# A change to a kernel

A Trainium2 kernel in raw Bass. Each change is traced through the code before it is run; then its result is given, and at the end why.

## The inputs

From the reference program:

~~~python
kernel_name = 'mk_seq_preln_d2_jaxref_r8_bd11f4'
~~~

The reference program's inputs, by name, type and shape:

~~~text
L0_attn_x: float32 [4, 256, 256]
L0_attn_Wqkv: float32 [256, 384]
L0_attn_bqkv: float32 [384]
L0_attn_Wout: float32 [256, 256]
L0_attn_bout: float32 [256]
L0_ffn_gate_w: float32 [32, 256]
L0_ffn_Wg: float32 [32, 256, 96]
L0_ffn_Wu: float32 [32, 256, 96]
L0_ffn_Wd: float32 [32, 96, 256]
L0_ffn_cWg: float32 [16, 256, 128]
L0_ffn_cWu: float32 [16, 256, 128]
L0_ffn_cWd: float32 [16, 128, 256]
L1_attn_w_in: float32 [256, 256]
L1_attn_b_in: float32 [256]
L1_attn_fm_in_w: float32 [1024, 256]
L1_attn_fm_conv_w: float32 [512, 4]
L1_attn_fm_conv_b: float32 [512]
L1_attn_fm_xproj_w: float32 [160, 512]
L1_attn_fm_dt_w: float32 [512, 128]
L1_attn_fm_dt_b: float32 [512]
L1_attn_fm_A_log: float32 [512, 16]
L1_attn_fm_D: float32 [512]
L1_attn_fm_out_w: float32 [256, 512]
L1_attn_bm_in_w: float32 [1024, 256]
L1_attn_bm_conv_w: float32 [512, 4]
L1_attn_bm_conv_b: float32 [512]
L1_attn_bm_xproj_w: float32 [160, 512]
L1_attn_bm_dt_w: float32 [512, 128]
L1_attn_bm_dt_b: float32 [512]
L1_attn_bm_A_log: float32 [512, 16]
L1_attn_bm_D: float32 [512]
L1_attn_bm_out_w: float32 [256, 512]
L1_attn_ln_g: float32 [256]
L1_attn_ln_b: float32 [256]
L1_attn_w_out: float32 [256, 256]
L1_attn_b_out: float32 [256]
L1_ffn_lut: float32 [16]
L1_ffn_gate_idx: int32 [688, 256]
L1_ffn_up_idx: int32 [688, 256]
L1_ffn_down_idx: int32 [256, 688]
~~~

## The kernel

This version passes the check below. Parts that the changes do not touch are left out, as marked.

~~~python
from contextlib import ExitStack
import numpy as np
import concourse.bass as bass
from concourse import mybir
ALU = mybir.AluOpType
ACT = mybir.ActivationFunctionType
AX = mybir.AxisListType
F32 = mybir.dt.float32
F32R = mybir.dt.float32r
U32 = mybir.dt.uint32
I32 = mybir.dt.int32
P = 128
D = 256
KC = D // P
NSEQ, SEQ = 4, 256
T = NSEQ * SEQ
NB = T // P
HALF = 512
NH = T // HALF
# ... lines 20 to 25 left out
NEXP, TOPK, INTER = 32, 4, 96
NCH, CINTER = 16, 128
SMALL = 0.05
EB = NEXP * INTER // P
MOE_IT = 8
MOE_K = 5
MOE_WN = 2 * KC * P + D
ESLOT = [0, 1, 0, 1, 2]
# ... lines 34 to 40 left out
FB = [(m * P, min(P, FI - m * P)) for m in range((FI + P - 1) // P)]
LUT = 16
FM, UP = FB[-1][0], P // 2
BW = UP + FB[-1][1]
LUTW = KC * (2 * FM + BW) + len(FB) * D
LCH = 865
assert MOE_K * LCH >= LUTW and 2 * MOE_IT == LUT
START = 5
class Core:
    def __init__(self, nc, ctx):
        self.nc, self.ctx, self.used, self.at, self.size = nc, ctx, [], {}, {}
    def sem(self, name):
        self.used.append(self.nc.alloc_semaphore(name=name))
        return self.used[-1]
    def counters(self, prefix, names, by):
        found = [self.sem(prefix + n) for n in names.split()]
# ... lines 57 to 65 left out
    def sb(self, ctx, name, shape, dt=F32):
        made = ctx.enter_context(self.nc.sbuf_tensor(name, shape, dt))
        self.size[made.name] = 4 * int(np.prod(shape[1:]))
        self.at[made.name] = self.nc.sbuf_base - self.size[made.name]
        return made
# ... lines 71 to 82 left out
def constants(c, g):
    nc = c.nc
    s_set, s_const = c.sem("s_set"), c.sem("s_const")
    with nc.Block() as block:
        @block.gpsimd
        def _(e):
            e.memset(g.ident[:, :], 0.0).then_inc(s_set, 1)
# ... lines 90 to 92 left out
            e.affine_select(out=g.ident[:, :], in_=g.ident[:, :], compare_op=ALU.not_equal, fill=1.0,
                            base=0, pattern=[[-1, P]], channel_multiplier=1).then_inc(s_const, 1)
            e.wait_ge(s_const, 2)
def layernorm(c, g, name, src, feat, loads=None, beside=None, xn=None, table=None):
    nc = c.nc
    sem = lambda n: c.sem(f"{name}_{n}")
    s_stat, s_aggr, s_var, s_sd, s_r, s_xn, s_tp, s_ev = map(sem, "stat aggr var sd r xn tp ev".split())
    with ExitStack() as ctx:
# ... lines 101 to 106 left out
        with nc.Block() as block:
# ... lines 108 to 139 left out
            def _(e):
# ... lines 141 to 145 left out
                e.activation(feat[:, 0, :], ps[:, 0, :], ACT.Copy).then_inc(s_ev, 1)
            @block.tensor
            def _(e):
                for k in range(KC):
                    for n in range(NB):
                        e.wait_ge(s_xn, n + 1)
                        e.transpose(ps[:, k, n * P:(n + 1) * P], xn[:, n, k * P:(k + 1) * P],
                                    g.ident[:, :]).then_inc(s_tp, 1)
def attention(c, g, wt, beside):
    nc = c.nc
    sem = c.sem
    s_k, s_q, s_v, s_kh, s_kl, s_qh, s_ql, s_z, s_se, s_ma, s_pk, s_ea, s_ed, s_xb = map(
        sem, [f"at_{n}" for n in "k q v kh kl qh ql z se ma pk ea ed xb".split()])
    s_vz, s_bn = c.sem("at_vz"), c.sem("at_bn")
# ... lines 160 to 166 left out
    with ExitStack() as ctx:
# ... lines 168 to 189 left out
        pieces = [("k", p, h) if j is None else ("q", p, h, j) for h in range(NH)
                  for j in [None] + list(range(HJ)) for p in range(PAIRS)]
        FIRST = len(pieces) // NH
# ... lines 193 to 202 left out
        def half(h):
            return slice(h * HALF, (h + 1) * HALF)
        def unit(b, i, lag):
            back, u = divmod(i - lag, U)
            n = b * U + (i - lag)
            return (n, u, b + back) if not isinstance(b, int) or 0 <= n < NSEQ * U else None
# ... lines 209 to 213 left out
        def all_steps(e, step):
            for i in range(U):
                step(0, i)
            with e.Fori(1, NSEQ) as b:
# ... lines 218 to 221 left out
        with nc.Block() as block:
# ... lines 223 to 226 left out
            def _(e):
# ... lines 228 to 231 left out
                for part in range(2):
                    for again in range(2):
                        to = selk[:, part, :, :].rearrange("p r (a s d) -> p r a s d", a=2, s=4)
                        e.tensor_copy(to[:, :, :, 2 * part + again, :], g.ident[0:KV, 0:KV].rearrange(
                            "p (r a d) -> p r a d", a=2, d=HD)).then_inc(s_se, 1)
                for part in range(2):
                    for again in range(2):
                        to = selq[:, part, :, :].rearrange("p r (a s d) -> p r a s d", a=2, s=4)
                        e.tensor_copy(to[:, :, :, 2 * again + part, :], g.ident[:, :].rearrange(
                            "p (r a d) -> p r a d", a=2, d=HD)).then_inc(s_se, 1)
                e.wait_ge(wt.at_in, wt.at_n)
                e.tensor_tensor(g.x[:, :, :], g.x[:, :, :],
                                wt.bout[:, :].unsqueeze(1).broadcast_to([P, NB, D]), ALU.add).then_inc(s_xb, 1)
                e.wait_ge(s_vz, 1)
                def copy_queries(n, u, s):
                    qb, j = divmod(u, HJ)
                    if j == 0:
                        if isinstance(n, int):
# ... lines 250 to 254 left out
                def copy_values(n, u, s):
                    if u == 0:
                        if isinstance(n, int):
# ... lines 258 to 262 left out
                def normalise(n, u, s):
                    e.wait_ge(s_ri, START + n + 1)
                    e.tensor_tensor(prob[:, u % NP, :, :], prob[:, u % NP, :, :],
                                    ri[:, u, :].unsqueeze(2).broadcast_to([P, GROUPS, SEQ]), ALU.mult
# ... lines 267 to 276 left out
            def _(e):
                def copied(t):
                    e.wait_ge(s_ed if t % 2 else s_ea, t // 2 + 1)
                def rows(ps, w):
                    for h in range(NH):
                        for k in range(KC):
                            mm = e.matmul(ps[:, half(h)], w[:, k, :], g.feat[:, k, half(h)], start=k == 0,
                                          stop=k == KC - 1)
                    return mm
                def pack(t):
# ... lines 287 to 289 left out
                    if what == "v":
                        e.wait_ge(s_v, 1)
                        for n in range(NB):
                            mm = e.transpose(at[:, n * KV:(n + 1) * KV], vT[KV:P, n * P:(n + 1) * P],
                                             g.ident[KV:P, KV:P])
                    elif what == "k":
                        _, p, h = pieces[t]
                        e.matmul(at, selk[:, 0, p, :], kh[:, half(h)], start=True, stop=False)
                        mm = e.matmul(at, selk[:, 1, p, :], kl[:, half(h)], start=False, stop=True)
                    else:
# ... lines 300 to 303 left out
                        e.matmul(at, selq[:, 0, r, :], qh[:, i, half(h)], start=True, stop=False)
                        mm = e.matmul(at, selq[:, 1, r, :], ql[:, i, half(h)], start=False, stop=True)
# ... lines 306 to 323 left out
                def turn(n, u, s):
# ... lines 325 to 328 left out
                    for kb in range(QB):
                        for gg in range(GROUPS):
                            mm = e.transpose(tps[:, kb, gg, :], prob[:, u % NP, gg, kb * P:(kb + 1) * P],
                                             g.ident[:, :])
# ... lines 333 to 357 left out
                def step(b, i):
                    if at := unit(b, i, SCORES):
                        scores(*at)
                    if isinstance(b, int) and b == 0:
# ... lines 362 to 376 left out
            def _(e):
                def unpack(t):
# ... lines 379 to 382 left out
                    if what == "k":
                        _, p, h = pieces[t]
                        for a in range(2):
                            i = e.tensor_scalar(kk[:, p, a, half(h)], at, only[:, a:a + 1], None, ALU.mult)
                        i.then_inc(s_ed, 1)
                    else:
                        _, p, h, j = pieces[t]
                        e.tensor_copy(qs[:, p, j, half(h)], at).then_inc(s_ed, 1)
# ... lines 391 to 420 left out
                def step(b, i):
                    if at := unit(b, i, SCORES):
                        maximum(*at)
                    for t in PER_STEP[i] if isinstance(b, int) and b == 0 and i < len(PER_STEP) else ():
                        unpack(t)
                    if at := unit(b, i, NORMAL):
                        inverse(*at)
                    if at := unit(b, i, TURN):
                        copy_out(*at)
                    if at := block_end(b, i, RESIDUAL):
                        residual(*at)
                all_steps(e, step)
            @block.scalar
            def _(e):
                def unpack(t):
                    what, at = pieces[t][0], BANKS[bank[t]]
                    if t % 2:
                        return
                    e.wait_ge(s_pk, t + 1)
                    if what == "k":
                        _, p, h = pieces[t]
                        for a in range(2):
                            i = e.activation(kk[:, p, a, half(h)], at, ACT.Copy, scale=only[:, a:a + 1])
                        i.then_inc(s_ea, 1)
                    elif what == "v":
                        e.activation(v[:, :, :], at.rearrange("p (n w) -> p n w", n=NB), ACT.Copy).then_inc(s_ea, 1)
                    else:
                        _, p, h, j = pieces[t]
                        e.activation(qs[:, p, j, half(h)], at, ACT.Copy).then_inc(s_ea, 1)
                e.preload_act_table_set("exp_and_others")
                e.wait_ge(s_k, 1)
                e.activation(kh[:, :], kps, ACT.Identity, bias=wt.bkv[0:KV, 0:1]).then_inc(s_kh, 1)
                e.wait_ge(s_kl, 1)
                e.activation(vT[KV:P, :], kvps[KV:P, :], ACT.Identity, bias=wt.bkv[KV:P, 0:1]).then_inc(s_v, 1)
                for i in range(KC):
                    e.wait_ge(s_q, i + 1)
                    e.activation(qh[:, i, :], qps[i], ACT.Identity, bias=wt.bq[:, i:i + 1]).then_inc(s_qh, 1)
                e.wait_ge(s_ma, 4)
                for t in range(FIRST):
                    unpack(t)
                def second_copy(n, u, s):
                    if u % 2:
                        e.wait_ge(s_pt, START + n + 1)
                        e.wait_ge(s_pv, START + n - 1)
                        e.activation(pT[:, u % 2, 1, :, :], tps[:, 1, :, :], ACT.Copy).then_inc(s_pa, 1)
                def exps(n, u, s):
                    e.wait_ge(s_mx, START + n + 1)
                    e.wait_ge(s_pt, START + n - (START - 1))
                    for gg in range(GROUPS):
                        a = e.activation(prob[:, u % NP, gg, :], sps[:, u % 2, gg, :], ACT.Exp,
                                         bias=mx[:, u, gg:gg + 1],
                                         accum_out=rs[:, u, gg:gg + 1])
                    a.then_inc(s_ex, 1)
                def heads_out(q, qb):
                    e.wait_ge(s_pv, START + (q + 1) * HJ)
                    e.wait_ge(s_op, START + q - 1)
                    e.activation(oT[:, qb, :, :].rearrange("p k t -> p (k t)"), ops[:, :],
                                 ACT.Copy).then_inc(s_oe, 1)
                def step(b, i):
                    for t in PER_STEP[i] if isinstance(b, int) and b == 0 and i < len(PER_STEP) else ():
                        unpack(t)
                    if at := unit(b, i, TURN):
                        second_copy(*at)
                    if at := unit(b, i, SCORES):
                        exps(*at)
                    if at := block_end(b, i, VALUES):
                        heads_out(*at)
                all_steps(e, step)
HIGH = 3.0e38
def experts(c, g, dram, wt, ctx):
    nc, sem = c.nc, c.sem
# ... lines 492 to 498 stand in the diff
    s_ye, s_yv, s_yt, s_yx, s_lf = map(sem, [f"ex_{n}" for n in "ye yv yt yx lf".split()])
    s_g, s_u, s_d = c.counters("ex_", "g u d", nc.tensor)
    s_wl, s_tc, s_a, s_le2, s_al = c.counters("ex_", "wl tc a le al", nc.vector)
    s_wh, s_si, s_ah = c.counters("ex_", "wh si ah", nc.scalar)
    s_la, = c.counters("ex_", "la", nc.gpsimd)
    K, LAST = MOE_K, MOE_IT * MOE_K
    ZA, ZW = ESLOT[-1], MOE_K - 1
    xh, xl = (c.sb(ctx, n, [P, KC, T], F32R) for n in ("xh", "xl"))
    wr = c.sb(ctx, "wr", [P, MOE_K, MOE_WN])
    wh, wl = (c.sb(ctx, n, [P, MOE_K, MOE_WN], F32R) for n in ("wh", "wl"))
# ... lines 509 to 514 stand in the diff
    lut_i = g.lut_f.bitcast(I32)
    mv, sm = c.sb(ctx, "ln2_mv", [P, NB, 2]), c.sb(ctx, "ln2_sm", [P, 4, NB])
    xn = c.sb(ctx, "ln2_xn", [P, NB, D])
    var, sd, r, q = (sm[:, i, :] for i in range(4))
    gh, gl = (c.sb(ctx, n, [P, KC, NEXP], F32R) for n in ("gate_h", "gate_l"))
    lT = c.sb(ctx, "lgT", [NEXP, T])
    lg, rest = (c.sb(ctx, n, [P, NB, NEXP + TOPK]) for n in ("lg", "rest"))
    m8 = c.sb(ctx, "m8", [P, NB, 8])
    xp, me = (c.sb(ctx, n, [P, NB, NEXP]) for n in ("xp", "me"))
    rsm = c.sb(ctx, "rsm", [P, 2, NB])
    cw = c.sb(ctx, "cw", [P, NB, NCW])
    gw, mean, off = c.sb(ctx, "gw", [P, KC, D]), c.sb(ctx, "mean", [P, P]), c.sb(ctx, "off", [P, KC, P])
    gps, ups = c.ps(ctx, "gps", [P, T]), c.ps(ctx, "ups", [P, T])
# ... lines 528 to 533 stand in the diff
        e.wait_ge(s_w[slot], loaded)
        e.activation(wh[:, slot, :], wr[:, slot, :], ACT.Copy).then_inc(s_wh, 1)
    def split_low(e, slot, done):
        e.wait_ge(s_wh, START + done)
        e.tensor_tensor(wl[:, slot, :], wr[:, slot, :], wh[:, slot, :].bitcast(F32), ALU.subtract).then_inc(s_wl, 1)
    with nc.Block() as block:
        @block.sync
        def _(e):
            def load(index, slot):
                e.dma_start(wr[:, slot, :], dram["moe_w"][index, :, :].rearrange("a p n -> (a p) n")
                            ).then_inc(s_w[slot], 16)
# ... lines 545 to 558 stand in the diff
                            e.dma_start(cwb[p0:p1, s, :],
                                        dram["cw"][bass.ds(4 * j + (r0 + p0) // INTER, 1), :]
                                        .broadcast_to([p1 - p0, T])).then_inc(s_c[k], 16)
                    else:
                        e.dma_start(cwb[:, s, :], dram["cw"][bass.ds(2 * j + (NEXP + k - 3), 1), :]
                                    .broadcast_to([P, T])).then_inc(s_c[k], 16)
# ... lines 565 to 571 stand in the diff
        def _(e):
            e.wait_ge(wt.late_in, wt.late_n)
            e.activation(gh[:, :, :], wt.gate[:, :, :], ACT.Copy).then_inc(s_gh, 1)
            e.wait_ge(s_var, 1)
            e.activation(sd, var, ACT.Sqrt).then_inc(s_sd, 1)
            e.preload_act_table_set("exp_and_others")
            split_high(e, 0, 16)
            for k in range(KC):
                e.wait_ge(s_tp, NB * (k + 1))
                e.activation(xh[:, k, :], yps[:, k, :], ACT.Copy).then_inc(s_hi, 1)
            e.wait_ge(s_lt, 1)
            e.activation(lT[:, half(0)], ltps[:, half(0)], ACT.Copy).then_inc(s_lT, 1)
            for k in range(KC):
                e.activation(gw[:, k, :], wt.w_out[:, k, :], ACT.Identity, scale=wt.ln[:, 0, k:k + 1]).then_inc(s_gw, 1)
            e.wait_ge(s_1d, 1)
            for k in range(KC):
                e.activation(off[:, k, :], mean[:, :], ACT.Identity, scale=wt.ln[:, 1, k:k + 1]).then_inc(s_of, 1)
# ... lines 589 to 608 stand in the diff
            e.activation(yT[:, 0, :], yps[:, 0, :], ACT.Copy).then_inc(s_ye, 1)
        @block.vector
        def _(e):
            for n in range(NB):
                e.bn_aggr(mv[:, n, :], g.stats[:, n, :]).then_inc(s_aggr, 1)
            e.wait_ge(s_aggr, NB)
            e.tensor_scalar(var, mv[:, :, 1], EPS, None, ALU.add).then_inc(s_var, 1)
            e.wait_ge(s_gh, 1)
            e.tensor_tensor(gl[:, :, :], wt.gate[:, :, :], gh[:, :, :].bitcast(F32), ALU.subtract).then_inc(s_gl, 1)
            e.wait_ge(s_sd, 1)
            e.reciprocal(r, sd).then_inc(s_r, 1)
            e.wait_ge(s_r, 1)
            e.tensor_tensor(q, r, r, ALU.mult).then_inc(s_r, 1)
            e.wait_ge(s_r, 2)
            e.tensor_tensor(q, q, var, ALU.mult).then_inc(s_r, 1)
            e.wait_ge(s_r, 3)
            e.tensor_scalar(q, q, -0.5, 1.5, ALU.mult, ALU.add).then_inc(s_r, 1)
            e.wait_ge(s_r, 4)
            e.tensor_tensor(r, r, q, ALU.mult).then_inc(s_r, 1)
            e.wait_ge(s_r, 5)
            for n in range(NB):
                e.tensor_scalar(xn[:, n, :], g.x[:, n, :], mv[:, n, 0:1], r[:, n:n + 1],
                                ALU.subtract, ALU.mult).then_inc(s_xn, 1)
            split_low(e, 0, 1)
            for k in range(KC):
                e.wait_ge(s_hi, k + 1)
                e.tensor_tensor(xl[:, k, :], yps[:, k, :], xh[:, k, :].bitcast(F32), ALU.subtract).then_inc(s_lo, 1)
            e.wait_ge(s_lt, 2)
            e.tensor_copy(lT[:, half(1)], ltps[:, half(1)]).then_inc(s_lT, 1)
            e.wait_ge(s_lg, 1)
            e.wait_ge(s_pad, 1)
            e.tensor_copy(lg[:, :, 0:NEXP], lps).then_inc(s_le, 1)
            e.wait_ge(s_le, 1)
            for n in range(NB):
                e.max(m8[:, n, :], lg[:, n, :]).then_inc(s_m8, 1)
            e.wait_ge(s_m8, NB)
            e.tensor_tensor(xp[:, :, :], lg[:, :, 0:NEXP], m8[:, :, TOPK:TOPK + 1].broadcast_to([P, NB, NEXP]),
                            ALU.subtract).then_inc(s_sh, 1)
            for n in range(NB):
                e.match_replace(rest[:, n, :], m8[:, n, :], lg[:, n, :], -HIGH).then_inc(s_mr, 1)
            e.wait_ge(s_mr, NB)
            e.wait_ge(s_ex, 1)
            e.scalar_tensor_tensor(me[:, :, :], rest[:, :, 0:NEXP], -HIGH, xp[:, :, :], ALU.is_equal,
                                   ALU.mult).then_inc(s_me, 1)
            e.wait_ge(s_me, 1)
            e.tensor_reduce(rsm[:, 0, :], me[:, :, :], AX.X, ALU.add).then_inc(s_sm, 1)
            e.wait_ge(s_sm, 1)
            e.reciprocal(rsm[:, 1, :], rsm[:, 0, :]).then_inc(s_rc, 1)
            e.wait_ge(s_rc, 1)
            e.tensor_tensor(cw[:, :, 0:NEXP], me[:, :, :], rsm[:, 1, :].unsqueeze(2)
                            .broadcast_to([P, NB, NEXP]), ALU.mult).then_inc(s_cw, 1)
            e.wait_ge(s_cw, 1)
            pair = cw[:, :, 0:NEXP].rearrange("p n (c a) -> p n c a", a=2)
            e.tensor_tensor(cw[:, :, NEXP:NCW], pair[:, :, :, 0], pair[:, :, :, 1], ALU.add).then_inc(s_pr, 1)
            e.wait_ge(s_pr, 1)
            e.tensor_scalar(cw[:, :, NEXP:NCW], cw[:, :, NEXP:NCW], SMALL, None, ALU.mult).then_inc(s_pr, 1)
            e.wait_ge(s_wp, 1)
            e.tensor_tensor(wt.w_out[:, :, :], gw[:, :, :], wps[:, 0:1, :].broadcast_to([P, KC, D]),
                            ALU.subtract).then_inc(s_wo, 1)
# ... lines 668 to 688 stand in the diff
                                        g.iota_l[:, bass.ds(2 * j + q, 1)], g.lutb[:, bass.ds(2 * j + q, 1)],
                                        ALU.is_equal, ALU.mult).then_inc(s_le2, 1)
# ... lines 691 to 697 stand in the diff
            e.tensor_copy(yT[:, 1, :], yps[:, 1, :]).then_inc(s_yv, 1)
            for n in range(NB):
                e.wait_ge(s_yt, n // 2 + 1)
                yb = gps if n < NB // 2 else ups
                e.tensor_tensor(g.x[:, n, :], yb[:, (n % 4) * D:(n % 4 + 1) * D], g.x[:, n, :],
                                ALU.add).then_inc(s_yx, 1)
        @block.gpsimd
        def _(e):
            e.memset(lg[:, :, NEXP:], HIGH).then_inc(s_pad, 1)
# ... lines 707 to 712 stand in the diff
            with e.Fori(0, MOE_IT) as j:
                for k in range(K):
                    n, s = j * K + k, ESLOT[k]
                    for q in range(2):
                        e.wait_ge(s_le2, START + n * 2 + q + 1)
                        e.wait_ge(s_la, START + n * 2 + q)
                        part = g.lutw[:, k * LCH:(k + 1) * LCH]
                        e.tensor_tensor(part, part, lt[:, q, :], ALU.add).then_inc(s_la, 1)
        @block.tensor
        def _(e):
            def rows(ps, slot, part, done):
                for h in range(NH):
                    terms = [(w, x, q) for q in range(KC) for w, x in ((wh, xh), (wh, xl), (wl, xh))]
                    for i, (w, x, q) in enumerate(terms):
                        o = (part * KC + q) * P
                        mm = e.matmul(ps[:, half(h)], w[:, slot, o:o + P], x[:, q, half(h)],
                                      start=i == 0, stop=i == len(terms) - 1)
                mm.then_inc(done, 1)
            def down(slot, wslot):
                for q in range(KC):
                    o = 2 * KC * P + q * P
                    for w, x in ((wh, ah), (wl, ah), (wh, al)):
                        for h in range(NH):
                            mm = e.matmul(yps[:, q, half(h)], w[:, wslot, o:o + P], x[:, slot, half(h)],
                                          start=False, stop=False, skip_group_check=True)
                mm.then_inc(s_d, 1)
            for k in range(KC):
                for n in range(NB):
                    e.wait_ge(s_xn, n + 1)
                    e.transpose(yps[:, k, n * P:(n + 1) * P], xn[:, n, k * P:(k + 1) * P],
                                g.ident[:, :]).then_inc(s_tp, 1)
            e.wait_ge(s_gl, 1)
            for k in range(KC):
                e.wait_ge(s_hi, k + 1)
                for h in range(NH):
                    e.matmul(ltps[:, half(h)], gh[:, k, :], xh[:, k, half(h)], start=k == 0, stop=False)
                    e.matmul(ltps[:, half(h)], gl[:, k, :], xh[:, k, half(h)], start=False, stop=False)
                e.wait_ge(s_lo, k + 1)
                for h in range(NH):
                    mm = e.matmul(ltps[:, half(h)], gh[:, k, :], xl[:, k, half(h)], start=False, stop=k == KC - 1)
                    if k == KC - 1:
                        mm.then_inc(s_lt, 1)
            e.wait_ge(s_lT, NH)
            for n in range(NB):
                mm = e.transpose(lps[:, n, :], lT[:, n * P:(n + 1) * P], g.ident[0:NEXP, 0:NEXP])
            mm.then_inc(s_lg, 1)
            e.wait_ge(s_wl, START + 1)
            rows(gps, 0, 0, s_g)
            e.wait_ge(s_gw, KC)
            e.wait_ge(s_1d, 1)
            for k in range(KC):
                e.matmul(wps[:, 0, :], mean[:, :], gw[:, k, :], start=k == 0, stop=k == KC - 1)
            e.wait_ge(s_of, KC)
            for k in range(KC):
                mm = e.matmul(wps[:, 1, :], off[:, k, :], wt.w_out[:, k, :], start=k == 0, stop=k == KC - 1)
            mm.then_inc(s_wp, 1)
            e.wait_ge(s_cw, 1)
            e.wait_ge(s_pr, 2)
            for n in range(NB):
# ... lines 772 to 781 stand in the diff
                                  skip_group_check=True)
            mm.then_inc(s_d, 2)
            def blocks(j):
                for k in range(K):
                    n, after = j * K + k, (k + 1) % K
                    more = not isinstance(n, int) or n + 1 < LAST
                    if more:
                        e.wait_ge(s_wl, START + n + 2)
                        e.wait_ge(s_tc, START + n + 1)
                        rows(gps, after, 0, s_g)
                    e.wait_ge(s_al, START + n + 1)
                    if more:
                        rows(ups, after, 1, s_u)
                    down(ESLOT[k], k)
            with e.Fori(0, MOE_IT - 1) as j:
                blocks(j)
            blocks(MOE_IT - 1)
            e.wait_ge(s_ye, 1)
            e.wait_ge(s_yv, 1)
            for n in range(NB):
                yb = gps if n < NB // 2 else ups
                for q in range(KC):
                    o = (n % 4) * D + q * P
                    mm = e.transpose(yb[:, o:o + P], yT[:, q, n * P:(n + 1) * P], g.ident[:, :])
                if n % 2:
                    mm.then_inc(s_yt, 1)
NSEG = 4
NHS = HALF // SEQ
PSTEP = 2 * DS
SSTEP = 2 * PSTEP
STEPS = NSEG * SSTEP
ROWS = 4
UBUF, CBUF, PBUF, DABUF = 3, 3, 2, 3
LATE = 2
GATE_AT = 1
BEHIND = 2
NEVER = 10 ** 6
LPARTS = [slice(i * LUTW // 8, (i + 1) * LUTW // 8) for i in range(8)]
WPARTS = [slice(i * D, (i + 1) * D) for i in range(2 * DI // D)]
class Side:
    def __init__(self, program):
        self.program, self.due = program, -1
    def advance(self, step):
        while self.due <= step:
            self.due = next(self.program, NEVER)
    def finish(self):
        self.advance(NEVER - 1)
def on_pool(n):
    return n % 8 in (1, 4, 6) and n % PSTEP < PSTEP - LATE
def pool_steps(n):
    full, part = divmod(n, PSTEP)
    return full * sum(on_pool(i) for i in range(PSTEP)) + sum(on_pool(i) for i in range(part))
def vector_steps(n):
    return n - pool_steps(n)
def place(n):
    pair = n // PSTEP
    return n // SSTEP, pair, 2 * (pair % 2) + n % 2, n % 2, n // 2, n // 2 % ROWS
def summed(pair):
    order = []
    for n in range(pair * PSTEP, (pair + 1) * PSTEP):
        if not on_pool(n):
            order.append(n)
        if n - LATE >= pair * PSTEP and on_pool(n - LATE):
            order.append(n - LATE)
    return order
def mamba_weights(c, dram, dr, w):
    chunks = lambda n: dram[f"{dr}_{n}"].rearrange("(k p) n -> p k n", p=P)
    e = c.nc.sync
    w.ready = c.kept(dr + "_w_in")
    e.dma_start(w.cvw[:, :, :], chunks("conv_w")).then_inc(w.ready, 16)
# ... lines 852 to 862 left out
def mamba(c, g, dram, wt, ws, acc, hh, hl, sc):
    nc = c.nc
    sem = lambda n: c.sem("mb_" + n)
    by_seq = lambda ap: ap.rearrange("p (b s) -> p b s", s=SEQ)
    s_in, s_h, s_hh, s_hl, s_wp, s_wh, s_wl = map(sem, "in h hh hl wp wh wl".split())
    s_pad, s_A, s_dd, s_dg, s_res, s_lh, s_ll = map(sem, "pad A dd dg res lh ll".split())
    s_x, s_raw, s_c, s_cv, s_z, s_zc, s_xi, s_sz = map(sem, "x raw c cv z zc xi sz".split())
    s_tap, s_cs = sem("tap"), sem("cs")
    s_xb, s_bcc, s_bc, s_xl, s_lr, s_dm, s_ab, s_e1, s_ln, s_mx, s_dt, s_dtc, s_u = map(
        sem, "xb bcc bc xl lr dm ab e1 ln mx dt dtc u".split())
    s_rb, s_rc = ([sem(f"row_{n}{i}") for i in range(ROWS)] for n in "bc")
    s_da, s_ub, s_sc, s_hv, s_hp, s_av, s_ap, s_sk, s_g, s_om, s_oa = map(
        sem, "da ub sc hv hp av ap sk g om oa".split())
    xi, sz, dt, u, raw, e1 = sc.xi, sc.sz, sc.dt, sc.u, sc.raw, sc.e1
    RB, RC, uB, hS, hV, hP = sc.RB, sc.RC, sc.uB, sc.hS, sc.hV, sc.hP
    with ExitStack() as ctx:
# ... lines 879 to 887 left out
        def in_rows(e, k, m, to, done):
            terms = [(wp, x, q) for q in range(KC) for wp, x in ((sc.wh, hh), (sc.wh, hl), (sc.wl, hh))]
            for i, (wp, x, q) in enumerate(terms):
                if i == 3:
                    yield
                mm = e.matmul(to[:, :], wp[:, q, m * P:(m + 1) * P], x[:, q, half_of(k)], start=i == 0,
# ... lines 894 to 903 left out
        def conv_tensor(e, k, m):
# ... lines 905 to 918 left out
            mm.then_inc(s_c, 1)
        def project_tensor(e, k):
            e.wait_ge(s_wl, len(WPARTS) * (k // 2 + 1))
            e.wait_ge(s_hl, KC * min(k + 1, NH))
# ... lines 923 to 963 left out
        def dt_tensor(e, k, d):
# ... lines 965 to 970 left out
            elif d == 2:
                e.wait_ge(s_bcc, k + 1)
            elif d == 3:
# ... lines 974 to 976 left out
        def out_tensor(e, k, t0):
            w = ws[k // 2]
            e.wait_ge(s_g, DB * (k + 1))
# ... lines 980 to 990 left out
        def last_out_tensor(e):
# ... lines 992 to 994 left out
            e.wait_ge(s_g, DB * k + 2)
# ... lines 996 to 1002 left out
            for q in range(2, DB):
                e.wait_ge(s_g, DB * k + q + 1)
# ... lines 1005 to 1038 left out
        def split_scalar(e):
            e.wait_ge(sc.win_in, 32)
            e.wait_ge(s_u, DB + 2)
            for i, p in enumerate(WPARTS):
# ... lines 1043 to 1045 left out
                e.activation(S0[:, :].rearrange("p (k n) -> p k n", k=KC), sc.win[:, :, p], ACT.Copy).then_inc(s_wp, 1)
                e.activation(sc.wh[:, :, p], sc.win[:, :, p], ACT.Copy).then_inc(s_wh, 1)
        def copy_x(e, k, m):
            e.wait_ge(s_x, DB * k + m + 1)
            if m >= 2:
                e.wait_ge(s_c, DB * (k - 1) + m - 1)
            elif k == 1:
                e.wait_ge(s_cs, (DCONV - 1) * DB)
            e.activation(raw[:, m % 2, :, PADC:PADC + SEQ], by_seq(S0[:, :]), ACT.Copy).then_inc(s_raw, 1)
        def copy_conv(e, k, m):
            e.wait_ge(s_c, DB * (k - 1) + m + 1)
# ... lines 1057 to 1059 left out
        def copy_z(e, k, m):
# ... lines 1061 to 1063 left out
            e.activation(sz[:, k % 2, m, :], GZ[k][m][:, :], ACT.Copy).then_inc(s_zc, 1)
        def diagonals(e, m):
            e.wait_ge(s_c, DB)
            for t in range(DCONV):
                e.activation(sc.dg[:, m, t, :], g.ident[:, :], ACT.Identity,
                             scale=ws[1].cvw[:, m, t:t + 1]).then_inc(s_dg, 1)
        def silu_x(e, k):
            e.wait_ge(s_cv, DB * k)
            e.activation(xi[:, k % 2, :, :], xi[:, k % 2, :, :], ACT.Silu).then_inc(s_xi, 1)
        def silu_z(e, k):
            e.wait_ge(s_zc, DB * (k + 1))
            e.activation(sz[:, k % 2, :, :], sz[:, k % 2, :, :], ACT.Silu).then_inc(s_sz, 1)
        def copy_rows(e, k):
# ... lines 1077 to 1079 left out
            e.activation(sc.bcr[:, :], S1[0:2 * DS, :], ACT.Copy).then_inc(s_bcc, 1)
            e.wait_ge(s_bcc, k + 1)
            e.dma_start(dram["bc"][:, half_of(k)], sc.bcr[:, :]).then_inc(s_bc, 16)
        def copy_low_rank(e, k):
# ... lines 1084 to 1086 left out
            e.activation(sc.dtr[:, :], S0[:, :], ACT.Copy).then_inc(s_lr, 1)
# ... lines 1088 to 1099 left out
        def keep_dt(e, k, d):
            e.wait_ge(s_u, DB * k + d + 1)
            e.activation(dt[:, k % 2, d, :], DTB[d][:, :], ACT.Copy).then_inc(s_dtc, 1)
# ... lines 1103 to 1119 left out
        def first_dt_scalar(e, blocks):
            if 0 in blocks:
                copy_rows(e, 0)
                copy_low_rank(e, 0)
                for d in blocks:
                    exp_abs(e, 0, d)
                for d in blocks:
                    log(e, 0, d)
                for d in blocks:
                    keep_dt(e, 0, d)
                return
            for i, d in enumerate(blocks):
# ... lines 1132 to 1178 left out
        def table_scalar(e):
            for i, p in enumerate(LPARTS):
                yield 34 + 2 * i
                e.activation(sc.lh[:, p], g.lutw[:, p], ACT.Copy).then_inc(s_lh, 1)
# ... lines 1183 to 1216 left out
        def split_vector(e):
            for i, p in enumerate(WPARTS):
                yield 59 + 2 * i
                e.wait_ge(s_wp, i + 1)
# ... lines 1221 to 1263 left out
        with nc.Block() as block:
            @block.sync
            def _(e):
                mamba_weights(c, dram, "bm", ws[1])
                rows = STEPS // 2
                row = lambda r, at: dram["bc"][at + r % DS:at + r % DS + 1, half_of(r // (SSTEP // 2))].broadcast_to([P, HALF])
# ... lines 1270 to 1283 left out
            def _(e):
# ... lines 1285 to 1289 left out
                for w in ws:
                    e.wait_ge(w.ready, w.count)
                    for d in range(DB):
                        e.tensor_scalar(w.dD[:, d, :], g.ident[:, :], w.Dv[:, d:d + 1], None,
                                        ALU.mult).then_inc(s_dd, 1)
                e.tensor_tensor(g.x[:, :, :], g.x[:, :, :], wt.b_out[:, :].unsqueeze(1).broadcast_to([P, NB, D]),
# ... lines 1296 to 1317 left out
            def _(e):
                for h in range(NH):
                    for m in range(KC):
# ... lines 1321 to 1325 left out
                        e.activation(hh[:, m, hs], acc[:, m, hs], ACT.Copy).then_inc(s_hh, 1)
# ... lines 1327 to 1329 left out
                def take(m):
# ... lines 1331 to 1333 left out
                    e.activation(raw[:, m % 2, :, PADC:PADC + SEQ], by_seq(XB[m % 2][:, :]), ACT.Copy).then_inc(s_raw, 1)
                    e.activation(xi[:, 0, m, :], XB[m % 2][:, :], ACT.Identity, bias=ws[0].cvb[:, m:m + 1],
                                 scale=ws[0].cvw[:, m, PADC:DCONV]).then_inc(s_tap, 1)
                def silu(m):
                    e.wait_ge(s_cs, (DCONV - 1) * (m + 1))
                    e.activation(xi[:, 0, m, :], xi[:, 0, m, :], ACT.Silu).then_inc(s_xi, 1)
                def silu_gate(m):
                    e.wait_ge(s_z, m + 1)
                    e.activation(sz[:, 0, m, :], GZ[0][m][:, :], ACT.Silu).then_inc(s_zc, 1)
# ... lines 1343 to 1355 left out
                for i, w in enumerate(ws):
# ... lines 1357 to 1359 left out
                    e.activation(w.A[:, :, :], w.A[:, :, :], ACT.Copy, scale=-1.0).then_inc(s_A, 1)
                Side(first_dt_scalar(e, (0, 1))).finish()
                side = None
                for n in range(STEPS):
# ... lines 1364 to 1378 left out
                    e.activation(to[:, :, first], sc.zero[:, :], ACT.Copy).then_inc(s_da, 1)
# ... lines 1380 to 1384 left out
            def _(e):
# ... lines 1386 to 1392 left out
                def gate(pair, b):
# ... lines 1394 to 1397 left out
                    e.tensor_tensor(sz[:, seg % 2, d, :], ya[b][:, :], sz[:, seg % 2, d, :], ALU.mult).then_inc(s_g, 1)
# ... lines 1399 to 1405 left out
                for h in range(NH):
# ... lines 1407 to 1420 left out
                for m in range(DB):
                    for t in range(DCONV):
                        e.tensor_scalar(sc.dg[:, m, t, :], g.ident[:, :], ws[0].cvw[:, m, t:t + 1], None,
# ... lines 1424 to 1461 left out
            def _(e):
                def add(n, at, done):
                    return e.matmul(ya[n % 2][:, :], g.ident[:, :], at, start=False, stop=False,
                                    skip_group_check=True).then_inc(done, 1)
                for h in range(NH):
# ... lines 1467 to 1471 left out
                def whole(program):
                    for _ in program:
                        pass
# ... lines 1475 to 1499 left out
                e.wait_ge(s_h, KC * NH)
                for d in range(DB - 1):
                    dt_tensor(e, 0, d)
                for pair in range(STEPS // PSTEP):
# ... lines 1504 to 1508 left out
                    for i, n in enumerate(summed(pair)):
                        if n % 2 == begun and begun < 2:
                            d = 2 * (pair % 2) + begun
                            if pair:
                                e.wait_ge(s_g, 2 * pair - 1 + begun)
# ... lines 1514 to 1527 left out
def finish(c, g, out, wt, acc, lh, ll):
    nc = c.nc
    sem = lambda n: c.sem("fo_" + n)
    s_t, s_z, s_bs, s_ag, s_va, s_ln, s_r, s_nw, s_x, s_xn, s_tp, s_hi, s_lo = map(
        sem, "t z bs ag va ln r nw x xn tp hi lo".split())
    s_g, s_u, s_si, s_a, s_ah, s_al, s_y, s_xo, s_o = map(sem, "g u si a ah al y xo o".split())
    M, HB = len(FB), NB // NH
    tables = [(h, m) for h in range(NH) for m in range(M)]
# ... lines 1536 to 1538 left out
    with ExitStack() as ctx:
# ... lines 1540 to 1546 left out
        pt = [c.ps(ctx, f"fo_t{h}", [P, HB, D]) for h in range(NH)]
        pz = [c.ps(ctx, f"fo_z{h}", [P, HB, D]) for h in range(NH)]
# ... lines 1549 to 1552 left out
        blocks = lambda h: slice(h * HB, (h + 1) * HB)
        half_of = lambda h: slice(h * HALF, (h + 1) * HALF)
        with nc.Block() as block:
            @block.tensor
            def _(e):
                def turn(h):
                    for k in range(KC):
                        for n in range(HB):
                            e.wait_ge(s_xn, h * HB + n + 1)
                            mm = e.transpose(turned[h][:, k, n * P:(n + 1) * P], xn[:, h * HB + n, k * P:(k + 1) * P],
                                             g.ident[:, :])
                        mm.then_inc(s_tp, 1)
                def gates(i):
                    h, m = tables[i]
                    o, r = FB[m]
                    if m == 0:
                        e.wait_ge(s_lo, KC * (h + 1))
                    if i >= 2:
                        e.wait_ge(s_a, i - 1)
                    if m == M - 1:
# ... lines 1573 to 1576 left out
                        mm.then_inc(s_g, 1)
                        return
                    for j, (wh, wl, sem) in enumerate(((gh, gl, s_g), (uh, ul, s_u))):
# ... lines 1580 to 1583 left out
                        mm.then_inc(sem, 1)
# ... lines 1585 to 1600 left out
                for h in range(NH):
                    for n in range(HB):
                        at = slice((h * HB + n) * P, (h * HB + n + 1) * P)
                        for k in range(KC):
                            mm = e.transpose(pt[h][:, n, k * P:(k + 1) * P], acc[:, k, at], g.ident[:, :])
                    mm.then_inc(s_t, 1)
                for h in range(NH):
# ... lines 1608 to 1621 left out
            def _(e):
                def variance(l, h, count, done):
# ... lines 1624 to 1627 left out
                    e.tensor_scalar(va[:, l, blocks(h)], mv[:, l, blocks(h), 1], EPS, None, ALU.add).then_inc(s_va, 1)
                def inverse(l, h, count):
                    v, r, q = (x[:, l, blocks(h)] for x in (va, ri, qq))
# ... lines 1631 to 1655 left out
                def low_x(h):
                    for k in range(KC):
                        e.wait_ge(s_hi, h * KC + k + 1)
                        e.tensor_tensor(xl[:, k, half_of(h)], turned[h][:, k, :], xh[:, k, half_of(h)].bitcast(F32),
                                        ALU.subtract).then_inc(s_lo, 1)
                def act(i):
                    h, m = tables[i]
                    r = FB[m][1]
                    e.wait_ge(s_si, i + 1)
# ... lines 1665 to 1711 left out
            def _(e):
                def inverse(l, h, count):
                    v, r = va[:, l, blocks(h)], ri[:, l, blocks(h)]
# ... lines 1715 to 1718 left out
                def high_x(h):
                    for k in range(KC):
                        e.wait_ge(s_tp, h * KC + k + 1)
                        e.activation(xh[:, k, half_of(h)], turned[h][:, k, :], ACT.Copy).then_inc(s_hi, 1)
                def silu(i):
                    m = tables[i][1]
                    r, at = FB[m][1], UP if m == M - 1 else 0
                    e.wait_ge(s_g, i + 1)
                    if i >= 2:
                        e.wait_ge(s_a, i - 1)
                    e.activation(si[at:at + r, i % 2, :], gate_up[i % 2][0][0:r, :], ACT.Silu).then_inc(s_si, 1)
                def high(i):
# ... lines 1731 to 1733 left out
                    e.activation(ah[0:r, m, half_of(h)], a[0:r, i % 2, :], ACT.Copy).then_inc(s_ah, 1)
# ... lines 1735 to 1756 left out
class Shared:
    pass
def build(nc, dram, out):
    with ExitStack() as ctx:
# ... lines 1761 to 1765 left out
        g.ident = c.sb(ctx, "ident", [P, P])
# ... lines 1767 to 1786 left out
        def first_loads():
# ... lines 1788 to 1793 left out
            e.dma_start(wt.bout[:, :], dram["bout"].broadcast_to([P, D])).then_inc(s, 16)
            wt.at_n = 6 * 16
        def later_loads():
# ... lines 1797 to 1801 left out
            e.dma_start(wt.b_out[:, :], dram["b_out"].broadcast_to([P, D])).then_inc(s, 16)
            e.dma_start(wt.ln[:, 0, :], dram["ln_g"]).then_inc(s, 16)
            e.dma_start(wt.ln[:, 1, :], dram["ln_b"]).then_inc(s, 16)
            e.dma_start(g.lutb[:, :], dram["lut"].broadcast_to([P, LUT])).then_inc(s, 16)
# ... lines 1806 to 1810 left out
        with ExitStack() as moe:
            g.lut_f = c.sb(moe, "lut_f", [P, MOE_K * LCH])
# ... lines 1813 to 1815 left out
        place_of_table = c.sb(ctx, "lut_hl", [P, 2 * LUTW])
        lh, ll = (c.over(n, [P, LUTW], place_of_table, F32R, skip=4 * i * LUTW) for i, n in enumerate(("lut_h", "lut_l")))
# ... lines 1818 to 1854 left out
def kernel(**inputs):
# ... lines 1856 to 1866 left out
    large = by_hidden(f["L0_ffn_Wg"], f["L0_ffn_Wu"], f["L0_ffn_Wd"], EB).reshape(MOE_IT, 3, P, MOE_WN)
    small = by_hidden(f["L0_ffn_cWg"], f["L0_ffn_cWu"], f["L0_ffn_cWd"], NCH).reshape(MOE_IT, 2, P, MOE_WN)
    moe = np.concatenate([large, small], axis=1).reshape(MOE_IT * MOE_K, P, MOE_WN)
# ... lines 1870 to 1906 left out
~~~

## The check

Each version is built for the chip and then run in the instruction-level simulator with its race detector on. The run must end, and the outputs must be finite and agree with the reference within bounds. A version can fail by a data race, a semaphore race, a deadlock, NaN or inf, wrong values, a read of memory that it has not written, or a refusal by the build. The simulator fills memory that was never written with NaN and refuses most reads of bytes that still belong to an earlier tile.

## Change 1, to the kernel above

~~~diff
--- before.py
+++ after.py
@@ -492,7 +492,7 @@
     s_aggr, s_var, s_sd, s_r, s_xn, s_tp, s_hi, s_lo = map(sem, [f"ln2_{n}" for n in "aggr var sd r xn tp hi lo".split()])
     s_gh, s_gl, s_lg, s_lt, s_lT, s_pad, s_le, s_m8, s_mr, s_sh, s_ex, s_me, s_sm, s_rc, s_cw, s_pr, s_ct, s_te = map(
         sem, [f"rt_{n}" for n in "gh gl lg lt lT pad le m8 mr sh ex me sm rc cw pr ct te".split()])
-    s_1d, s_gw, s_of, s_wp, s_wo = map(sem, [f"rt_{n}" for n in "1d gw of wp wo".split()])
+    s_1d, s_gw, s_of, s_wp, s_wo, s_sel, s_cb, s_cc, s_tg = map(sem, [f"rt_{n}" for n in "1d gw of wp wo sel cb cc tg".split()])
     s_w = [sem(f"ex_w{k}") for k in range(MOE_K)]
     s_c = [sem(f"ex_c{k}") for k in range(MOE_K)]
     s_z, lut_in, cw_out = sem("ex_z"), sem("ex_lut_in"), sem("ex_cw_out")
@@ -509,6 +509,7 @@
     ah, al = (c.sb(ctx, n, [P, 3, T], F32R) for n in ("ah", "al"))
     cwT = c.sb(ctx, "cwT", [NCW, T])
     cwb = c.sb(ctx, "cwb", [P, 3, T])
+    sel = c.sb(ctx, "cw_sel", [P, P])
     si = c.sb(ctx, "si", [P, 3, T])
     yT = c.sb(ctx, "yT", [P, KC, T])
     lt = c.sb(ctx, "lt", [P, 2, LCH])
@@ -528,6 +529,7 @@
     yps = c.ps(ctx, "yps", [P, KC, T])
     ltps, lps = gps[0:NEXP, :], ups[:, 0:NB * NEXP].rearrange("p (n e) -> p n e", n=NB)
     ctps, wps = yps[0:NCW, 0, :], yps[:, 1, 0:2 * D].rearrange("p (a d) -> p a d", a=2)
+    cbps = yps[:, 1, :]
     def half(h):
         return slice(h * HALF, (h + 1) * HALF)
     def split_high(e, slot, loaded):
@@ -545,14 +547,17 @@
             for n in range(2):
                 load(slice(n, n + 1), n)
             e.dma_start(lut_i[:, 0:LUTW], dram["lut_idx"]).then_inc(lut_in, 16)
-            e.wait_ge(s_te, NH)
+            e.wait_ge(s_te, 1)
+            e.wait_ge(s_tg, 1)
             e.dma_start(dram["cw"], cwT[:, :]).then_inc(cw_out, 16)
             e.wait_ge(cw_out, 16)
             def blocks(j):
                 for k in range(K):
                     n, s = j * K + k, ESLOT[k]
                     e.wait_ge(s_tc, START + (n - 1 if k >= 2 else n - 2))
-                    if k < 3:
+                    if isinstance(n, int) and n == 0:
+                        pass
+                    elif k < 3:
                         r0 = k * P
                         cut = (r0 // INTER + 1) * INTER - r0
                         for p0, p1 in [(0, cut), (cut, P)]:
@@ -565,7 +570,8 @@
                     if not isinstance(n, int) or n + 2 < LAST:
                         e.wait_ge(s_wl, START + n - 2)
                         load(bass.ds(n + 2, 1), (k + 2) % K)
-            with e.Fori(0, MOE_IT - 1) as j:
+            blocks(0)
+            with e.Fori(1, MOE_IT - 1) as j:
                 blocks(j)
             blocks(MOE_IT - 1)
         @block.scalar
@@ -589,20 +595,26 @@
             e.wait_ge(s_sh, 1)
             e.activation(xp[:, :, :], xp[:, :, :], ACT.Exp).then_inc(s_ex, 1)
             e.preload_act_table_set("silu_and_others")
+            e.wait_ge(s_g, START + 1)
+            e.activation(gps[:, :], gps[:, :], ACT.Silu).then_inc(s_si, 1)
             e.wait_ge(s_ct, 1)
             e.activation(cwT[:, half(0)], ctps[:, half(0)], ACT.Copy).then_inc(s_te, 1)
+            e.wait_ge(s_cb, 1)
+            e.activation(cwb[:, ESLOT[0], half(0)], cbps[:, half(0)], ACT.Copy).then_inc(s_cc, 1)
             def blocks(j):
                 for k in range(K):
                     n, s = j * K + k, ESLOT[k]
                     if not isinstance(n, int) or n + 1 < LAST:
                         e.wait_ge(s_d, START + n)
                         split_high(e, (k + 1) % K, j * 16 + (16 if k < K - 1 else 32))
-                    e.wait_ge(s_g, START + n + 1)
-                    e.activation(gps[:, :], gps[:, :], ACT.Silu).then_inc(s_si, 1)
+                    if not isinstance(n, int) or n:
+                        e.wait_ge(s_g, START + n + 1)
+                        e.activation(gps[:, :], gps[:, :], ACT.Silu).then_inc(s_si, 1)
                     e.wait_ge(s_d, START + n + 1)
                     e.wait_ge(s_a, START + n + 1)
                     e.activation(ah[:, s, :], ups[:, :], ACT.Copy).then_inc(s_ah, 1)
-            with e.Fori(0, MOE_IT - 1) as j:
+            blocks(0)
+            with e.Fori(1, MOE_IT - 1) as j:
                 blocks(j)
             blocks(MOE_IT - 1)
             e.wait_ge(s_d, START + LAST + 2)
@@ -668,21 +680,27 @@
             e.scalar_tensor_tensor(wt.b_out[:, :], wps[:, 1, :], float(D), wt.b_out[:, :], ALU.mult,
                                    ALU.add).then_inc(s_wo, 1)
             e.wait_ge(s_ct, 2)
-            e.tensor_copy(cwT[:, half(1)], ctps[:, half(1)]).then_inc(s_te, 1)
-            e.wait_ge(lut_in, 16)
-            e.tensor_copy(g.lut_f[:, 0:LUTW], lut_i[:, 0:LUTW]).then_inc(s_lf, 1)
-            e.wait_ge(s_lf, 1)
+            e.tensor_copy(cwT[:, half(1)], ctps[:, half(1)]).then_inc(s_tg, 1)
+            e.wait_ge(s_cb, NH)
+            e.tensor_copy(cwb[:, ESLOT[0], half(1)], cbps[:, half(1)]).then_inc(s_cc, 1)
             def blocks(j):
                 for k in range(K):
                     n, s = j * K + k, ESLOT[k]
                     if not isinstance(n, int) or n + 1 < LAST:
                         split_low(e, (k + 1) % K, n + 2)
                     e.wait_ge(s_si, START + n + 1)
-                    e.wait_ge(s_c[k], (j + 1) * (32 if k < 3 else 16))
+                    if isinstance(n, int) and n == 0:
+                        e.wait_ge(s_cc, NH)
+                    else:
+                        e.wait_ge(s_c[k], (j + (0 if k == 0 else 1)) * (32 if k < 3 else 16))
                     e.tensor_tensor(si[:, s, :], gps[:, :], cwb[:, s, :], ALU.mult).then_inc(s_tc, 1)
                     e.wait_ge(s_tc, START + n + 1)
                     e.wait_ge(s_u, START + n + 1)
                     e.tensor_tensor(ups[:, :], ups[:, :], si[:, s, :], ALU.mult).then_inc(s_a, 1)
+                    if isinstance(n, int) and n == 0:
+                        e.wait_ge(lut_in, 16)
+                        e.tensor_copy(g.lut_f[:, 0:LUTW], lut_i[:, 0:LUTW]).then_inc(s_lf, 1)
+                        e.wait_ge(s_lf, 1)
                     e.wait_ge(s_la, START + 2 * n)
                     for q in range(2):
                         e.tensor_scalar(lt[:, q, :], g.lut_f[:, k * LCH:(k + 1) * LCH],
@@ -691,7 +709,8 @@
                     e.wait_ge(s_ah, START + n + 1)
                     e.tensor_tensor(al[:, s, :], ups[:, :], ah[:, s, :].bitcast(F32),
                                     ALU.subtract).then_inc(s_al, 1)
-            with e.Fori(0, MOE_IT - 1) as j:
+            blocks(0)
+            with e.Fori(1, MOE_IT - 1) as j:
                 blocks(j)
             blocks(MOE_IT - 1)
             e.wait_ge(s_d, START + LAST + 2)
@@ -707,6 +726,9 @@
             e.memset(mean[:, :], 1.0 / D).then_inc(s_1d, 1)
             e.memset(wh[:, ZW, :].bitcast(F32), 0.0).then_inc(s_z, 1)
             e.memset(ah[:, ZA, :].bitcast(F32), 0.0).then_inc(s_z, 1)
+            e.tensor_copy(sel[:, 0:INTER], g.ident[:, 0:1].broadcast_to([P, INTER])).then_inc(s_sel, 1)
+            e.tensor_copy(sel[:, INTER:], g.ident[:, 1:2].broadcast_to([P, P - INTER])).then_inc(s_sel, 1)
+            e.wait_ge(s_lo, KC)
             e.memset(g.lutw[:, :], 0.0).then_inc(s_z, 1)
             e.memset(g.lut_f[:, LUTW:], 0.0).then_inc(s_z, 1)
             e.wait_ge(s_z, 4)
@@ -772,10 +794,14 @@
                 mm = e.transpose(ctps[:, n * P:(n + 1) * P], cw[:, n, :], g.ident[:, :])
                 if n % (NB // NH) == NB // NH - 1:
                     mm.then_inc(s_ct, 1)
+            e.wait_ge(s_sel, 2)
+            e.wait_ge(s_wo, 2)
+            for h in range(NH):
+                e.wait_ge((s_te, s_tg)[h], 1)
+                e.matmul(cbps[:, half(h)], sel[0:2, :], cwT[0:2, half(h)], start=True, stop=True).then_inc(s_cb, 1)
             rows(ups, 0, 1, s_u)
             e.wait_ge(s_z, 2)
-            e.wait_ge(s_te, NH)
-            e.wait_ge(s_wo, 2)
+            e.wait_ge(s_tc, START + 1)
             for q in range(KC):
                 for h in range(NH):
                     mm = e.matmul(yps[:, q, half(h)], wh[:, ZW, 0:P], ah[:, ZA, half(h)], start=True, stop=False,
~~~

### Trace

1. The hunks in order.
 - Names: four semaphores, s_sel, s_cb, s_cc, s_tg.
 - Space: `sel` [128,128] fp32 in SBUF, 512 bytes a partition.
 - PSUM: alias `cbps = yps[:,1,:]`, two banks.
 - Sync: waits s_te 1 and s_tg 1; skips the cwb load for n=0; peels j=0.
 - Scalar: the n=0 Silu on gps moves before the s_ct wait; copies cbps half 0 into cwb slot 0; peels j=0.
 - Vector: its cwT copy signals s_tg; copies cbps half 1; the lut_f conversion moves into n=0; the s_c[0] target drops by one round; peels j=0.
 - Pool: two copies build sel, then a wait on s_lo.
 - Tensor: two matmuls sel × cwT into cbps; the yps initialisation now waits s_tc START+1 in place of s_te and s_wo.

2. Are the values of the replacement right? ESLOT is [0,1,0,1,2]. For k=0 the removed load gave partitions 0 to 95 row 0 of cw and 96 to 127 row 1 (`cut` = 96, j=0). `sel[:, 0:INTER]` is ident column 0, so row 0 holds 1 and row 1 holds 0; columns 96 to 127 take ident column 1, the reverse. `sel[0:2,:]` transposed times `cwT[0:2, half]` gives cwT row 0 for outputs 0 to 95 and row 1 for 96 to 127. The values match.

3. Is the matmul legal? Both operands are fp32 and start at partition 0 with two contraction rows. The output is [128,512] fp32, which is 2 KiB, one bank. `start=True` clears only that bank's bits. Each [P,T] plane of yps is 4096 bytes, so half 0 and half 1 are whole, separate banks. The sel copies on Pool are SBUF to SBUF, with [128,1] broadcast to 96 and 32 columns. No operand rule is broken.

4. Who writes the matmul's inputs? sel: two Pool copies, and Tensor waits s_sel 2. cwT half 0: Scalar with s_te. Half 1: Vector with s_tg. `(s_te, s_tg)[h]` matches each half to its writer. ident comes from an earlier block, and its users here only read.

5. Does cbps overwrite live data? wps is yps[:,1,0:512], exactly bank 0 of cbps. Vector reads it in the two operations that increment s_wo, and Tensor waits s_wo 2 first. The older transposed x in that plane was read by Scalar (s_hi) and Vector (s_lo); Tensor had waited both up to KC for the logits. Both banks are free.

6. Collisions while copying: Scalar reads bank 0 after s_cb 1 while Tensor may be writing bank 1. The Trainium skill's PSUM page puts collisions at bank × quadrant, so different banks are clean. Vector waits s_cb 2. Could Vector's ctps half 1 read meet a Tensor write? It lies in yps plane 0, and Tensor is writing plane 1.

7. The yps initialisation lost its explicit s_te NH and s_wo waits there. s_te 1, s_tg 1 and s_wo 2 are waited just above on the same engine, which protects plane 0. Plane 1 must outlive both cbps reads. Tensor waits `s_tc, START + 1`; Vector's first s_tc increment follows `e.wait_ge(s_cc, NH)`, which needs the increments of Scalar and of Vector. The only two increments of s_cc sum to 2, so no partial set meets the wait.

8. Can the new s_tc wait close a cycle? For n=0 Vector runs split_low of slot 1, needing s_wh START+2. Scalar gives it in `split_high(e, 1, 16)` after s_d ≥ START, the preset level, and a load issued at the beginning. Scalar's wait on s_d START+1 comes after that split. Vector then needs s_si START+1, given before s_ct, and s_cc 2. Then s_tc rises and Tensor initialises (s_d rises by 2). Vector's next wait, s_u START+1, was met by `rows(ups, 0, 1, s_u)` ahead of Tensor's s_tc wait. No cycle.

9. Early Silu: it waits s_g START+1 from rows(gps, 0). The following rows into gps wait s_tc START+1, so the in-place result survives. Scalar's earlier off, gw and exp work precedes it, so Tensor's wps work is not held. Counts: s_si is START+1 early, and n=1 gives START+2 with s_g START+2. The silu table is preloaded just before it.

10. Counts on s_c[0]: Sync loads at j=1 to 7, 32 each. Vector expects j·32: j=1, 32; j=4, 128; j=7, 224. Others keep (j+1): k=1 at j=0 expects 32; k=3 expects 16. The last trip has 7 loads and a target of 224. They agree.

11. cwb slots: slot 0 is next loaded for n=2, after s_tc START+1, hence after Vector's multiply and, through s_cc, after both new writes. At n=5 slot 0 waits START+3, the read of n=2. At n=35, Sync waits START+33, covering n=32. Ordered.

12. Peeled bodies: blocks(0), Fori 1 to 6, blocks(7) make 8 trips. Tensor and Pool keep their own loops and reach the same n. Weight loads at j=0 use n+2 = 2 to 6 and slots 2, 3, 4, 0, 1, as before.

13. lut_f: DMA fills 0:LUTW, Vector waits lut_in 16, converts, waits s_lf 1, then reads chunk 0. The tail above LUTW is Pool's memset. Can the k=4 chunk read it too early? At n=4 Vector waits s_la START+8, whose increments come after Pool's `e.wait_ge(s_z, 4)`. Closed.

14. Pool's wait on s_lo KC stands after the wh and ah zero memsets, the pad and the 1/D memset, so Tensor's s_z 2 and s_1d are not delayed by it. s_lo needs s_hi, the transposes and split_low of slot 0, none of which needs lutw. Its late memset still precedes Pool's first add.

15. New DRAM ordering: Sync's cw store needs both halves of cwT and waits s_te 1 and s_tg 1. Reads of dram["cw"] still follow cw_out 16.

16. Space: the printed experts tensors sum to 153608 bytes a partition before sel and 154120 after. g.x, ident, lut_f and lutw bring this near 197 KB; the remaining weights and feat are allocated in lines left out, so the total cannot be formed. Growth is 512 bytes. The handling and total of semaphores are also left out; four are added.

17. Weighing: the riskiest new access is reusing yps plane 1 as cbps between wps and the down-projection accumulator. `e.wait_ge(s_wo, 2)` closes its start, and `e.wait_ge(s_tc, START + 1)` backed by `e.wait_ge(s_cc, NH)` closes its end. Values, counts and progress all close. The remaining doubt is unseen space. The forecast is a pass.

Verdict before the run: it passes the check (chance of passing: 86 in 100).

### Result

The version passed the check. It also gave the right result on a Trainium2 chip.

## Why change 1 passed

A near version failed with a semaphore race:

~~~text
SemaphoreRace: PE (I-2285) waits for semaphore $171 rt_te >= 1, which can be met by Activation (I-1576) (incremented it to 1) and also by DVE (I-1803) (incremented it to 2): on hardware the wait may pass after either.
~~~

From that version to this one:

~~~diff
--- before.py
+++ after.py
@@ -493,5 +493,5 @@
     s_gh, s_gl, s_lg, s_lt, s_lT, s_pad, s_le, s_m8, s_mr, s_sh, s_ex, s_me, s_sm, s_rc, s_cw, s_pr, s_ct, s_te = map(
         sem, [f"rt_{n}" for n in "gh gl lg lt lT pad le m8 mr sh ex me sm rc cw pr ct te".split()])
-    s_1d, s_gw, s_of, s_wp, s_wo, s_sel, s_cb, s_cc = map(sem, [f"rt_{n}" for n in "1d gw of wp wo sel cb cc".split()])
+    s_1d, s_gw, s_of, s_wp, s_wo, s_sel, s_cb, s_cc, s_tg = map(sem, [f"rt_{n}" for n in "1d gw of wp wo sel cb cc tg".split()])
     s_w = [sem(f"ex_w{k}") for k in range(MOE_K)]
     s_c = [sem(f"ex_c{k}") for k in range(MOE_K)]
@@ -548,5 +548,6 @@
                 load(slice(n, n + 1), n)
             e.dma_start(lut_i[:, 0:LUTW], dram["lut_idx"]).then_inc(lut_in, 16)
-            e.wait_ge(s_te, NH)
+            e.wait_ge(s_te, 1)
+            e.wait_ge(s_tg, 1)
             e.dma_start(dram["cw"], cwT[:, :]).then_inc(cw_out, 16)
             e.wait_ge(cw_out, 16)
@@ -680,5 +681,5 @@
                                    ALU.add).then_inc(s_wo, 1)
             e.wait_ge(s_ct, 2)
-            e.tensor_copy(cwT[:, half(1)], ctps[:, half(1)]).then_inc(s_te, 1)
+            e.tensor_copy(cwT[:, half(1)], ctps[:, half(1)]).then_inc(s_tg, 1)
             e.wait_ge(s_cb, NH)
             e.tensor_copy(cwb[:, ESLOT[0], half(1)], cbps[:, half(1)]).then_inc(s_cc, 1)
@@ -797,5 +798,5 @@
             e.wait_ge(s_wo, 2)
             for h in range(NH):
-                e.wait_ge(s_te, h + 1)
+                e.wait_ge((s_te, s_tg)[h], 1)
                 e.matmul(cbps[:, half(h)], sel[0:2, :], cwT[0:2, half(h)], start=True, stop=True).then_inc(s_cb, 1)
             rows(ups, 0, 1, s_u)
~~~

The easiest place to break was the hand-over of the two halves of `cwT` to the broadcast matmuls. Half 0 is copied by Scalar with `.then_inc(s_te, 1)`, half 1 by Vector with `.then_inc(s_tg, 1)`, and Tensor waits with `e.wait_ge((s_te, s_tg)[h], 1)`. Each wait can be met only by the engine that wrote that half.

In the near version both copies incremented `s_te`, and Tensor waited `s_te` for `h + 1`. The two engines' copies have no fixed order, so a value of 1 could mean that only Vector's half was ready, while the matmul for h = 0 reads Scalar's half. The message says this: PE waits for `rt_te >= 1`, "which can be met by Activation (I-1576)" and also by DVE (I-1803). The rule, that a wait must not be meetable by either of two increments that have no fixed order, comes from the message.

Sync's old wait for `NH` on the shared semaphore needed both increments, so it was safe; it became two waits for 1. `s_cc` may stay shared for the same reason: Vector waits for `NH`, which is all of its two increments. The plane-1 reuse is held by `e.wait_ge(s_wo, 2)` before the matmuls and `e.wait_ge(s_tc, START + 1)` before the initialisation. This version also gave the right result on the chip.

The trace in hindsight. Step 4 decided it: it pairs each half of `cwT` with its own semaphore. Step 7 adds why the shared `s_cc` is sound, because both increments are needed.

The recount agrees: `s_c[0]` gets 7 loads of 32, 224 at the last trip; the printed experts tensors sum to 153608 bytes and 154120 with `sel`; n = 35 waits START + 33.

Step 16 rested on left-out lines for the total space and the semaphore supply; the pass settles that both fit. Step 4 did not spell out what one shared semaphore would do, which is the near version's failure.

To carry over. When a consumer starts to wait for one of two pieces written by different engines, check that a partial count cannot be met by the other engine's increment. Where the two engines' increments have no fixed order, a shared semaphore was sound here only where the wait needed all of them.
